# A change to a kernel

A Trainium2 kernel in Tile. Each change is traced through the code before it is run; then its result is given, and at the end why.

## The inputs

The reference program's inputs, by name, type and shape:

~~~text
x: float32 [64, 256, 128]
adj: float32 [256, 256]
L0_gnn_w3_w: float32 [128, 256]
L0_gnn_w3_b: float32 [128]
L0_gnn_u3_w: float32 [128, 128]
L0_gnn_u3_b: float32 [128]
L0_gnn_w4_w: float32 [128, 256]
L0_gnn_w4_b: float32 [128]
L0_gnn_w5_w: float32 [128, 256]
L0_gnn_w5_b: float32 [128]
L0_gnn_u5_w: float32 [128, 128]
L0_gnn_u5_b: float32 [128]
L1_gnn_Theta1: float32 [640, 128]
L1_gnn_bias: float32 [128]
L2_gnn_weight: float32 [128, 128]
L2_gnn_bias: float32 [128]
L3_gnn_b_lin: float32 [256]
L3_gnn_a: float32 [256]
~~~

## The kernel

This version passes the check below.

~~~python
from contextlib import ExitStack
import concourse.bass as bass
import concourse.tile as tile
from concourse import mybir
from concourse.masks import make_identity
from concourse._compat import with_exitstack
F32 = mybir.dt.float32
AF = mybir.ActivationFunctionType
OP = mybir.AluOpType
AX = mybir.AxisListType
PSUM = bass.MemoryType.PSUM
P = 128
NB = 2
STEPS = 5
LN_EPS = 1e-5
NORM_EPS = 1e-12
ALPHA = 0.2
PE, DVE, ACT, POOL = ENGINES = (mybir.EngineType.PE, mybir.EngineType.DVE, mybir.EngineType.Activation, mybir.EngineType.Pool)
SLOTS = 64
@with_exitstack
def kernel_body(
    ctx: ExitStack,
    tc: tile.TileContext,
    x: bass.AP,
    adj: bass.AP,
    w3_w: bass.AP,
    w3_b: bass.AP,
    u3_w: bass.AP,
    u3_b: bass.AP,
    w4_w: bass.AP,
    w4_b: bass.AP,
    w5_w: bass.AP,
    w5_b: bass.AP,
    u5_w: bass.AP,
    u5_b: bass.AP,
    theta: bass.AP,
    l1_bias: bass.AP,
    l2_weight: bass.AP,
    l2_bias: bass.AP,
    b_lin: bass.AP,
    a_vec: bass.AP,
    out: bass.AP,
):
    nc = tc.nc
    B, N, D = x.shape
    NC = N // P
    NPAIR = B // NB
    E = b_lin.shape[0]
    NE = E // P
    const = ctx.enter_context(tc.tile_pool(name="const", bufs=1))
    work = ctx.enter_context(tc.tile_pool(name="work", bufs=2))
    relu_pool = ctx.enter_context(tc.tile_pool(name="relu", bufs=3))
    psum = ctx.enter_context(tc.tile_pool(name="psum", bufs=1, space=PSUM))
    banks = [psum.tile([P, NB * N], F32, name=f"bank{k}") for k in range(8)]
    s2v = banks[:2]
    s2p = banks[2].rearrange("p (b n) -> p b n", b=NB)
    pes = banks[3:5]
    clock = dict.fromkeys((PE, DVE, ACT, POOL), 0.0)
    SEEN = {PE: 0.25, DVE: 0.14, ACT: 0.18, POOL: 0.13}
    behind = [0.0]
    def ran(engine, us, *after):
        start = max(clock[engine], 0.0, *after)
        if engine == ACT:
            behind[0] = max(0.0, behind[0] - (start - clock[ACT])) + 0.024 * us
        clock[engine] = start + us
        return clock[engine] + SEEN[engine] + (behind[0] if engine == ACT else 0.0)
    spare = [[b, 0.0] for b in banks[5:]]
    def take():
        spare.sort(key=lambda b: b[1])
        return spare.pop(0)
    def by_feature(b):
        return b.rearrange("p (b n) -> p b n", b=NB)
    def by_token(b):
        return b.rearrange("p (b c n) -> p b c n", b=NB, c=NC)
    def bank(shape, name):
        spare.append(spare.pop(0))
        return spare[-1][0][:, :shape[1]]
    last, done = {}, [0]
    def in_order():
        traced = nc.cur_bb.bb.instructions
        for ins in traced[done[0]:]:
            if ins.engine not in ENGINES:
                continue
            if ins.engine in last:
                tc.add_manual_dep(ins, last[ins.engine],
                                  mybir.DependencyInfo(mybir.DependencyClass.NoSync, mybir.DependencyReason.DATA),
                                  reason="program order")
            last[ins.engine] = ins.name
        done[0] = len(traced)
    XIN = {}
    def load_x(p):
        if p >= NPAIR:
            return
        XIN[p] = work.tile([P, NB, NC, D], F32, name="xin", bufs=2)
        for b in range(NB):
            nc.sync.dma_start(XIN[p][:, b], x[p * NB + b].rearrange("(c p) d -> p c d", p=P))
    load_x(0)
    ident = const.tile([P, P], F32, name="ident")
    make_identity(nc, ident)
    minus_half = const.tile([P, NB * NC], F32, name="minus_half")
    nc.vector.memset(minus_half, -0.5)
    adj_n = const.tile([P, NC, N], F32, name="adj_n")
    nc.sync.dma_start(adj_n, adj.rearrange("(c p) m -> p c m", p=P))
    adj_t = const.tile([P, NC, N], F32, name="adj_t")
    adj_ti = const.tile([P, NC, N], F32, name="adj_ti")
    for c in range(NC):
        pt = bank([P, N], "pt")
        for k in range(NC):
            nc.tensor.transpose(pt[:, k * P:(k + 1) * P], adj_n[:, k, c * P:(c + 1) * P], ident)
        nc.vector.tensor_copy(adj_t[:, c, :], pt)
        nc.vector.tensor_copy(adj_ti[:, c, :], adj_t[:, c, :])
        nc.vector.tensor_add(adj_ti[:, c, c * P:(c + 1) * P], adj_t[:, c, c * P:(c + 1) * P], ident)
    adj_2 = const.tile([P, NC, N], F32, name="adj_2")
    for c in range(NC):
        pt = bank([P, N], "pt")
        for k in range(NC):
            nc.tensor.matmul(pt, adj_t[:, k, c * P:(c + 1) * P], adj_n[:, k, :], start=(k == 0), stop=(k == NC - 1))
        nc.vector.tensor_scalar(adj_2[:, c, :], pt, 2.0, None, op0=OP.mult)
    def load_transposed(w, name, scale=None):
        cols = w.shape[1]
        raw = work.tile([P, 2 * D], F32, name="w_raw", tag="short", bufs=12)
        nc.scalar.dma_start(raw[:, :cols], w)
        src = raw[:, :D]
        if cols == 2 * D:
            s = work.tile([P, D], F32, name="w_sum", tag="short", bufs=12)
            nc.vector.tensor_add(s, raw[:, :D], raw[:, D:])
            src = s
        pt = bank([P, P], "pt")
        nc.tensor.transpose(pt, src, ident)
        t = const.tile([P, P], F32, name=name)
        if scale is None:
            nc.vector.tensor_copy(t, pt)
        else:
            nc.vector.tensor_scalar(t, pt, scale, None, op0=OP.mult)
        return t
    w3t = load_transposed(w3_w, "w3t")
    u3t = load_transposed(u3_w, "u3t")
    w4t = load_transposed(w4_w, "w4t")
    w34 = const.tile([P, P], F32, name="w34")
    nc.vector.tensor_sub(w34, w3t, w4t)
    w5t = load_transposed(w5_w, "w5t")
    u5t = load_transposed(u5_w, "u5t", scale=0.5)
    braw = const.tile([P, 5], F32, name="braw")
    for k, v in enumerate((w3_b, w4_b, w5_b, u3_b, u5_b)):
        nc.scalar.dma_start(braw[:, k:k + 1], v.rearrange("(p o) -> p o", o=1))
    gate_b = const.tile([P, 3], F32, name="gate_b")
    nc.vector.tensor_add(gate_b[:, 0:1], braw[:, 0:1], braw[:, 3:4])
    nc.vector.tensor_add(gate_b[:, 1:2], braw[:, 1:2], braw[:, 3:4])
    nc.vector.tensor_add(gate_b[:, 2:3], braw[:, 2:3], braw[:, 4:5])
    nc.vector.tensor_scalar(gate_b[:, 0:2], gate_b[:, 0:2], 0.5, None, op0=OP.mult)
    bz, br, bh = gate_b[:, 0:1], gate_b[:, 1:2], gate_b[:, 2:3]
    th_raw = const.tile([P, 5, D], F32, name="th_raw")
    nc.scalar.dma_start(th_raw, theta.rearrange("(k f) o -> f k o", f=P))
    th = const.tile([P, 3, D], F32, name="th")
    nc.vector.tensor_add(th[:, 1:3, :], th_raw[:, 1:3, :], th_raw[:, 3:5, :])
    nc.vector.tensor_sub(th[:, 0, :], th_raw[:, 0, :], th[:, 2, :])
    w2 = const.tile([P, D], F32, name="w2")
    nc.scalar.dma_start(w2, l2_weight)
    def load_row(v, name):
        t = const.tile([P, D], F32, name=name)
        nc.scalar.dma_start(t, bass.AP(tensor=v.tensor, offset=v.offset, ap=[[0, P], [1, D]]))
        return t
    bias1 = load_row(l1_bias, "bias1")
    bias2 = load_row(l2_bias, "bias2")
    blin = const.tile([P, NE], F32, name="blin")
    acol = const.tile([P, NE], F32, name="acol")
    for k in range(NE):
        nc.scalar.dma_start(blin[:, k:k + 1], b_lin[k * P:(k + 1) * P].rearrange("(p o) -> p o", o=1))
        nc.scalar.dma_start(acol[:, k:k + 1], a_vec[k * P:(k + 1) * P].rearrange("(p o) -> p o", o=1))
    win = const.tile([P, NE, 63], F32, name="win")
    nc.vector.memset(win, 0.0)
    win_n = const.tile([P, NE, 63], F32, name="win_n")
    nc.vector.memset(win_n, 0.0)
    w2n = const.tile([P, N], F32, name="w2n")
    nc.vector.tensor_scalar(w2n, adj_t[:, 1, :], -1.0, None, op0=OP.mult)
    a_rep = work.tile([P, NE, P], F32, name="a_rep", tag="short", bufs=12)
    nc.vector.memset(a_rep, 1.0)
    for k in range(NE):
        nc.vector.tensor_scalar(win[:, k, 31:32], acol[:, k:k + 1], 1.0 - ALPHA, None, op0=OP.mult)
        nc.vector.tensor_scalar(win_n[:, k, 31:32], acol[:, k:k + 1], ALPHA - 1.0, None, op0=OP.mult)
        nc.vector.tensor_scalar(a_rep[:, k, :], a_rep[:, k, :], acol[:, k:k + 1], None, op0=OP.mult)
    pt = bank([P, P], "pt")
    for k in range(NE):
        nc.tensor.matmul(pt, adj_n[:, k, P:2 * P], a_rep[:, k, :], start=(k == 0), stop=(k == NE - 1))
    g2 = const.tile([P, P], F32, name="g2")
    nc.vector.tensor_scalar(g2, pt, ALPHA, None, op0=OP.mult)
    def inverse_root(t, op, value):
        nc.gpsimd.tensor_scalar(t, t, value, None, op0=op)
        nc.gpsimd.tensor_tensor(t, t, minus_half, op=OP.pow)
    def side_by_side(o, w, t, start=True, stop=True):
        for g in range(0, P, 32):
            nc.tensor.matmul(o[g:g + 32], w[:, g:g + 32], t, start=start, stop=stop, skip_group_check=True)
    def flat(t):
        return t.rearrange("p b n -> p (b n)")
    def project(pp, w, t, start=True, stop=True):
        side_by_side(pp, w, flat(t), start, stop)
    def mix_nodes(pm, h, a):
        pm = by_feature(pm)
        for b in range(NB):
            for c in range(NC):
                side_by_side(pm[:, b, :], h[:, b, c, :], a[:, c, :], c == 0, c == NC - 1)
    def to_feature(pt, h):
        pt = by_token(pt)
        for b in range(NB):
            for c in range(NC):
                nc.tensor.transpose(pt[:, b, c, :], h[:, b, c, :], ident)
    def to_token(pt, ht):
        pt = by_token(pt)
        for b in range(NB):
            for c in range(NC):
                nc.tensor.transpose(pt[:, b, c, :], ht[:, b, c * P:(c + 1) * P], ident)
    def project_token(pp, pairs):
        pp = by_token(pp)
        for b in range(NB):
            for c in range(NC):
                for k, (t, w) in enumerate(pairs):
                    side_by_side(pp[:, b, c, :], t[:, b, c * P:(c + 1) * P], w, k == 0, k == len(pairs) - 1)
    def feat(name, **kw):
        return work.tile([P, NB, N], F32, name=name, **kw)
    def tok(name, **kw):
        return work.tile([P, NB, NC, D], F32, name=name, **kw)
    def rows_of(t):
        return t.rearrange("p b c d -> p (b c) d")
    SHORT = dict(tag="short", bufs=12)
    PROJECT, MIX, TURN, PRODUCT, PRODUCTS = 0.86, 1.74, 0.69, 0.88, 2.64
    COPY, BIASED, TANH, ELEMENTS = 0.48, 0.58, 0.57, 0.61
    def norm(src, since, h):
        stats = work.tile([P, NB * NC, 6], F32, name="stats")
        mv = work.tile([P, NB * NC, 2], F32, name="mv")
        s, h = rows_of(src), rows_of(h)
        yield DVE, since
        for k in range(NB * NC):
            nc.vector.bn_stats(stats[:, k, :], s[:, k, :])
        for k in range(NB * NC):
            nc.vector.bn_aggr(mv[:, k, :], stats[:, k, :])
        nc.vector.tensor_scalar(mv[:, :, 0], mv[:, :, 0], -1.0, None, op0=OP.mult)
        t = ran(DVE, 1.12, since)
        yield POOL, t
        inverse_root(mv[:, :, 1], OP.add, LN_EPS)
        nc.gpsimd.tensor_mul(mv[:, :, 0], mv[:, :, 0], mv[:, :, 1])
        t = ran(POOL, 1.4, t)
        yield ACT, t
        for k in range(NB * NC):
            nc.scalar.activation(h[:, k, :], s[:, k, :], AF.Relu, bias=mv[:, k, 0:1], scale=mv[:, k, 1:2])
        return ran(ACT, 1.54, t)
    def copied(name, bank, t):
        c = feat(name, **(SHORT if name not in KEPT else KEPT[name]))
        nc.scalar.copy(c, by_feature(bank[0]))
        t = ran(ACT, COPY, t)
        spare.append([bank[0], t])
        return c, t
    KEPT = {"hT": dict(bufs=4), "hT3": {}, "s2n": {}, "lin": {}}
    READY = {}
    def front(p):
        x0 = XIN.pop(p)
        h = tok("h", **SHORT)
        t = yield from norm(x0, 0.0, h)
        yield PE, t, 1
        b = take()
        to_feature(b[0], h)
        t_h = t
        t = ran(PE, TURN, t, b[1])
        yield ACT, t
        hT, t_hT = copied("hT", b, t)
        for step in range(STEPS):
            yield PE, t_h, 1
            b = take()
            mix_nodes(b[0], h, adj_t)
            t = ran(PE, MIX, t_h, b[1])
            yield ACT, t
            mT, t_m = copied("mT", b, t)
            yield PE, t_m, 1
            pr = take()
            project(pr[0], u3t, hT, stop=False)
            project(pr[0], w4t, mT, start=False)
            t = ran(PE, 2 * PROJECT, t_m, t_hT, pr[1])
            yield ACT, t, 1
            r = take()
            nc.scalar.activation(r[0], pr[0], AF.Tanh, bias=br, scale=0.5)
            t = ran(ACT, TANH, t, r[1])
            yield DVE, t
            rh = feat("rh", **SHORT)
            nc.vector.scalar_tensor_tensor(rh, by_feature(r[0]), 1.0, hT, op0=OP.add, op1=OP.mult)
            t_rh = ran(DVE, ELEMENTS, t)
            spare.append([r[0], t_rh])
            yield PE, t_rh, 1
            project(pr[0], w34, mT, start=False)
            t_z = ran(PE, PROJECT, t)
            pv = take()
            project(pv[0], w5t, mT, stop=False)
            project(pv[0], u5t, rh, start=False)
            t = ran(PE, 2 * PROJECT, t_rh, pv[1])
            yield ACT, t_z
            nc.scalar.activation(pr[0], pr[0], AF.Tanh, bias=bz, scale=0.5)
            t_z = ran(ACT, TANH, t_z)
            yield ACT, t
            nc.scalar.activation(pv[0], pv[0], AF.Tanh, bias=bh, scale=1.0)
            t = ran(ACT, TANH, t)
            yield DVE, t
            d = feat("d", **SHORT)
            nc.vector.tensor_sub(d, by_feature(pv[0]), hT)
            t = ran(DVE, ELEMENTS, t)
            spare.append([pv[0], t])
            yield DVE, max(t_z, clock[DVE])
            nc.vector.scalar_tensor_tensor(by_feature(pr[0]), by_feature(pr[0]), 1.0, d, op0=OP.add, op1=OP.mult)
            ran(DVE, ELEMENTS, t_z)
            yield DVE, clock[DVE]
            hT_new = feat("hT", bufs=4)
            nc.vector.scalar_tensor_tensor(hT_new, by_feature(pr[0]), 0.5, hT, op0=OP.mult, op1=OP.add)
            hT = hT_new
            t_hT = ran(DVE, ELEMENTS)
            spare.append([pr[0], t_hT])
            yield PE, t_hT, 1
            b = take()
            to_token(b[0], hT)
            t = ran(PE, TURN, t_hT, b[1])
            if step < STEPS - 1:
                yield ACT, t
                h = tok("h", **SHORT)
                nc.scalar.copy(h, by_token(b[0]))
                t_h = ran(ACT, COPY, t)
                spare.append([b[0], t_h])
        yield DVE, t
        x1 = tok("x1")
        nc.vector.tensor_add(x1, x0, by_token(b[0]))
        t = ran(DVE, ELEMENTS, t)
        spare.append([b[0], t])
        h = tok("h", **SHORT)
        t_h = yield from norm(x1, t, h)
        yield PE, t_h, 1
        b = take()
        mix_nodes(b[0], h, adj_n)
        t = ran(PE, MIX, t_h, b[1])
        yield ACT, t
        c1T, t_c = copied("c1T", b, t)
        yield PE, t_h, 1
        b = take()
        to_feature(b[0], h)
        t = ran(PE, TURN, t_h, b[1])
        yield ACT, t
        hT, t = copied("hT", b, t)
        yield PE, t_h, 1
        b = take()
        mix_nodes(b[0], h, adj_2)
        t = ran(PE, MIX, t_h, b[1])
        yield ACT, t
        c2T, t = copied("c2T", b, t)
        yield PE, t, 1
        po = take()
        project_token(po[0], [(hT, th[:, 0, :]), (c1T, th[:, 1, :]), (c2T, th[:, 2, :])])
        t = ran(PE, PRODUCTS, t, po[1])
        yield DVE, t
        pt = rows_of(by_token(po[0]))
        nc.vector.tensor_add(pt, pt, bias1.unsqueeze(1).to_broadcast([P, NB * NC, D]))
        ran(DVE, ELEMENTS, t)
        yield DVE, clock[DVE]
        x2 = tok("x2")
        nc.vector.scalar_tensor_tensor(x2, by_token(po[0]), 0.0, x1, op0=OP.max, op1=OP.add)
        t = ran(DVE, ELEMENTS)
        spare.append([po[0], t])
        h = tok("h", **SHORT)
        t = yield from norm(x2, t, h)
        yield PE, t, 1
        b = take()
        mix_nodes(b[0], h, adj_ti)
        t = ran(PE, MIX, t, b[1])
        yield ACT, t
        yT, t = copied("yT", b, t)
        yield PE, t, 1
        po = take()
        project_token(po[0], [(yT, w2)])
        t = ran(PE, PRODUCT, t, po[1])
        yield DVE, t
        pt = rows_of(by_token(po[0]))
        nc.vector.tensor_add(pt, pt, bias2.unsqueeze(1).to_broadcast([P, NB * NC, D]))
        t = ran(DVE, ELEMENTS, t)
        yield ACT, t
        sq = tok("sq", **SHORT)
        nc.scalar.square(sq, by_token(po[0]))
        t = ran(ACT, COPY, t)
        yield DVE, t
        rn = work.tile([P, NB * NC], F32, name="rn")
        nc.vector.tensor_reduce(rn, rows_of(sq), AX.X, OP.add)
        t = ran(DVE, ELEMENTS, t)
        yield POOL, t
        inverse_root(rn, OP.max, NORM_EPS * NORM_EPS)
        t = ran(POOL, 1.25, t)
        yield DVE, t, 0, lambda: p < 2 or (p - 2, NC - 1) in TAILED
        x3 = tok("x3")
        for k in range(NB * NC):
            nc.vector.scalar_tensor_tensor(rows_of(x3)[:, k], pt[:, k], rn[:, k:k + 1], rows_of(x2)[:, k],
                                           op0=OP.mult, op1=OP.add)
        t = ran(DVE, 1.04, t)
        spare.append([po[0], t])
        h3 = tok("h3")
        t = yield from norm(x3, t, h3)
        yield PE, t, 1
        b = take()
        to_feature(b[0], h3)
        t = ran(PE, TURN, t, b[1])
        yield ACT, t
        hT, t_hT = copied("hT3", b, t)
        s2a = s2v[p % 2]
        yield PE, max(t_hT, t_s2v[p % 2])
        project(s2a, w2n[:, 0:P], hT)
        t_s2a = ran(PE, PROJECT, t_hT, t_s2v[p % 2])
        yield ACT, t_s2a
        s2c = feat("s2c")
        nc.scalar.copy(s2c, by_feature(s2a))
        t_s2c = t_s2a = ran(ACT, COPY, t_s2a)
        yield PE, t_hT, 1
        b = take()
        project(b[0], g2, hT)
        t = ran(PE, PROJECT, t_hT, b[1])
        yield ACT, t
        lin, t_lin = copied("lin", b, t)
        yield PE, t_hT, 1
        b = take()
        project(b[0], w2n[:, P:2 * P], hT)
        t = ran(PE, PROJECT, t_hT, b[1])
        yield ACT, t
        s2n, t_2 = copied("s2n", b, t)
        yield PE, t_hT, 1
        b = take()
        project(b[0], adj_t[:, 0, P:2 * P], hT)
        t = ran(PE, PROJECT, t_hT, b[1])
        yield ACT, t
        s1b = feat("s1b")
        nc.scalar.activation(s1b, by_feature(b[0]), AF.Identity, bias=blin[:, 1:2], scale=1.0)
        t_b = ran(ACT, BIASED, t)
        spare.append([b[0], t_b])
        yield PE, t_hT, 1
        b = take()
        project(b[0], adj_t[:, 0, 0:P], hT)
        t = ran(PE, PROJECT, t_hT, b[1])
        yield ACT, t
        s1a = feat("s1a")
        nc.scalar.activation(s1a, by_feature(b[0]), AF.Identity, bias=blin[:, 0:1], scale=1.0)
        t_n = ran(ACT, BIASED, t)
        spare.append([b[0], t_n])
        READY[p] = dict(x3=x3, h3=h3, hT=hT, s1=(s1a, s1b), s2a=by_feature(s2a), s2c=s2c, s2n=s2n, lin=lin, t_lin=t_lin,
                        since=(max(t_n, t_s2a, t_s2c), max(t_b, t_2)))
    def tail(p, ic, pe, since, x3, h3):
        yield DVE, since
        sc = feat("sc", **SHORT)
        nc.vector.tensor_add(sc, by_feature(pe), adj_n[:, ic, :].unsqueeze(1).to_broadcast([P, NB, N]))
        t = t_pe[p * NC + ic] = ran(DVE, ELEMENTS, since)
        ops = READY[p]
        yield POOL, max(t, ops["t_lin"])
        nc.gpsimd.tensor_add(sc, sc, ops["lin"])
        t = ran(POOL, 1.05, t, ops["t_lin"])
        yield DVE, t
        nmx = work.tile([P, NB], F32, name="nmx")
        nc.vector.tensor_reduce(nmx, sc, AX.X, OP.max, negate=True)
        t = ran(DVE, ELEMENTS, t)
        yield ACT, t
        sums = work.tile([P, NB], F32, name="sums")
        for b in range(NB):
            nc.scalar.activation(sc[:, b, :], sc[:, b, :], AF.Exp, bias=nmx[:, b:b + 1], scale=1.0,
                                 accum_out=sums[:, b:b + 1])
        t_s = ran(ACT, 1.0, t)
        yield PE, t_s, 1
        b = take()
        to_token(b[0], sc)
        t = ran(PE, TURN, t_s, b[1])
        yield ACT, t
        wT = tok("wT", **SHORT)
        nc.scalar.mul(wT, by_token(b[0]), 0.5)
        t = ran(ACT, COPY, t)
        spare.append([b[0], t])
        yield PE, t, 1
        b = take()
        po = b[0][:, :NB * D].rearrange("p (b d) -> p b d", b=NB)
        for k in range(NB):
            for c in range(NC):
                side_by_side(po[:, k, :], wT[:, k, c, :], h3[:, k, c, :], c == 0, c == NC - 1)
        t = ran(PE, PRODUCT, t, b[1])
        yield DVE, t_s
        rs = work.tile([P, NB], F32, name="rs")
        nc.vector.reciprocal(rs, sums)
        t_s = ran(DVE, 0.08, t_s)
        yield ACT, max(t, t_s)
        o = work.tile([P, NB, D], F32, name="o")
        for k in range(NB):
            nc.scalar.activation(o[:, k, :], po[:, k, :], AF.Tanh, scale=rs[:, k:k + 1])
        t = ran(ACT, 0.5, t, t_s)
        spare.append([b[0], t])
        yield POOL, t
        nc.gpsimd.tensor_scalar(o, o, 0.5, 0.5, op0=OP.mult, op1=OP.add)
        nc.gpsimd.tensor_add(o, o, x3[:, :, ic, :])
        ran(POOL, 1.1, t)
        nc.sync.dma_start(out[p * NB:(p + 1) * NB, ic * P:(ic + 1) * P, :].rearrange("b p d -> p b d"), o)
        TAILED.add((p, ic))
    NSLOT = NPAIR * SLOTS
    tiles = [[relu_pool.tile([P, 4, NB, N], F32, name=f"rl{k}", bufs=1), 0.0] for k in range(13)]
    MOST = {DVE: 8, ACT: 3, POOL: 2}
    held = dict.fromkeys(MOST, 0)
    following = [0, 0]
    begun = {}
    made = []
    left = {}
    t_pe = {}
    LAG = 2
    t_s2v = [0.0, 0.0]
    TAILED = set()
    def where(n):
        return n // SLOTS, n % SLOTS // 32, n % 32
    def half(e):
        return 0 if e == DVE or e == ACT and following[0] <= following[1] - LAG else 1
    def tile_ready(e):
        if e in begun:
            return 0.0
        n = following[half(e)]
        if n >= NSLOT or n // SLOTS not in READY or held[e] == MOST[e] or not tiles:
            return None
        return max(READY[n // SLOTS]["since"][half(e)], min(t[1] for t in tiles))
    def work_on_tile(e):
        if e not in begun:
            k = half(e)
            tiles.sort(key=lambda t: t[1])
            begun[e] = [following[k], k, *tiles.pop(0), 0]
            following[k] += 1
            held[e] += 1
        n, k, t, free, part = begun[e]
        p, ic, r = where(n)
        ops = READY[p]
        i0 = ic * P + r
        since = max(ops["since"][k], free)
        if e == DVE:
            whole = [P, 4, NB, N]
            rows = ops["s1"][0][:, :, i0:i0 + 97:32].rearrange("p b g -> p g b").unsqueeze(3)
            nc.vector.tensor_tensor(t, rows.to_broadcast(whole), ops["s2a"].unsqueeze(1).to_broadcast(whole), op=OP.min)
            done = ran(DVE, 2.2, since)
            t_s2v[p % 2] = done
            parts = 1
        elif e == ACT:
            if k and "s2p" not in ops:
                ops["s2p"] = s2p
                nc.scalar.copy(s2p, ops["s2n"])
                ran(ACT, COPY, since)
            parts = 2
            for g in (2 * part, 2 * part + 1):
                for b in range(NB):
                    i = i0 + g * 32
                    nc.scalar.activation(t[:, g, b, :], (s2p if k else ops["s2c"])[:, b, :], AF.Relu,
                                         bias=ops["s1"][k][:, b, i:i + 1], scale=-1.0)
            done = ran(ACT, 1.43 if k else 1.6, since)
        else:
            parts = 4
            for b in range(NB):
                i = i0 + part * 32
                nc.gpsimd.tensor_scalar(t[:, part, b, :], ops["s2n"][:, b, :], ops["s1"][1][:, b, i:i + 1], None, op0=OP.min)
            done = ran(POOL, 1.8, since)
        begun[e][4] += 1
        if part + 1 == parts:
            del begun[e]
            made.append((done, n, k, t, e))
    def score_ready():
        best = None
        for tile_ in made:
            p, ic, _ = where(tile_[1])
            block = p * NC + ic
            since = tile_[0]
            if block not in left:
                if block >= 2 and block - 2 not in t_pe:
                    continue
                since = max(since, t_pe.get(block - 2, 0.0))
            if best is None or since < best[0]:
                best = since, tile_
        return best
    scored = [0]
    def score(tile_):
        since, n, k, t, e = tile_
        p, ic, r = where(n)
        block = p * NC + ic
        pe = pes[block % 2]
        first = block not in left
        if first:
            left[block] = 64
        made.remove(tile_)
        left[block] -= 1
        w = win if e == ACT else win_n
        for g in range(4):
            nc.tensor.matmul(pe[g * 32:(g + 1) * 32, :], w[:, k, 31 - r:63 - r], flat(t[:, g]),
                             start=first, stop=(left[block] == 0), skip_group_check=True)
        free = ran(PE, PROJECT, since, t_pe.get(block - 2, 0.0))
        tiles.append([t, free])
        held[e] -= 1
        scored[0] += 1
        if left[block] == 0:
            begin((p, ic), tail(p, ic, pe, free, READY[p]["x3"], READY[p]["h3"]))
    CHAINS = {}
    STEPS_OF_FRONT, SPREAD, AHEAD = 109, 1.7, 2
    begun_fronts = [0]
    def begin(key, steps):
        CHAINS[key] = [steps, next(steps), 0]
    def begin_front():
        p = begun_fronts[0]
        load_x(p + 1)
        begin(p, front(p))
        begun_fronts[0] += 1
    def chain_ready(key, e):
        engine, since, bank, gate = (*CHAINS[key][1], 0, None)[:4] if len(CHAINS[key][1]) < 4 else CHAINS[key][1]
        if engine != e or bank and not spare or gate and not gate():
            return None
        if not isinstance(key, tuple) and key > 0 and spare:
            due = STEPS_OF_FRONT * (scored[0] / (2 * SLOTS) - (key - 2)) / SPREAD
            if CHAINS[key][2] > due + AHEAD:
                return None
        return max(since, min(b[1] for b in spare)) if bank else since
    def advance(key):
        chain = CHAINS[key]
        chain[1] = next(chain[0], None)
        chain[2] += 1
        if chain[1] is None:
            del CHAINS[key]
    in_order()
    now = dict.fromkeys(clock, 0.0)
    for e in clock:
        clock[e] = 0.0
    while scored[0] < 2 * NSLOT or CHAINS:
        while begun_fronts[0] < NPAIR and begun_fronts[0] < 2 + (scored[0] + 2 * SLOTS - 1) // (2 * SLOTS):
            begin_front()
        e = min(now, key=now.get)
        todo = []
        for key in CHAINS:
            since = chain_ready(key, e)
            if since is not None:
                todo.append((since, (0, key) if isinstance(key, tuple) else (1, key), key))
        if e == PE:
            best = score_ready()
            if best:
                todo.append((best[0], (2,), best[1]))
        else:
            since = tile_ready(e)
            if since is not None:
                todo.append((since, (2,), None))
        ready = [x for x in todo if x[0] <= now[e] + 0.05]
        if ready:
            _, (rank, *_), what = min(ready, key=lambda x: x[1])
            if rank < 2:
                advance(what)
            elif e == PE:
                score(what)
            else:
                work_on_tile(e)
            in_order()
            now[e] = max(now[e], clock[e])
        else:
            later = [x[0] for x in todo] + [t for t in now.values() if t > now[e]]
            now[e] = min(later) if later else now[e] + 1.0
    in_order()
_INS = ['x', 'adj', 'L0_gnn_w3_w', 'L0_gnn_w3_b', 'L0_gnn_u3_w', 'L0_gnn_u3_b', 'L0_gnn_w4_w', 'L0_gnn_w4_b',
        'L0_gnn_w5_w', 'L0_gnn_w5_b', 'L0_gnn_u5_w', 'L0_gnn_u5_b', 'L1_gnn_Theta1', 'L1_gnn_bias',
        'L2_gnn_weight', 'L2_gnn_bias', 'L3_gnn_b_lin', 'L3_gnn_a']
_OUTS = [((64, 256, 128), 'float32')]
def kernel(**inputs):
    import numpy as _np
    import concourse.bacc as _bacc
    import concourse.tile as _tile
    from concourse import mybir as _mybir
    from concourse.bass_utils import run_bass_kernel_spmd as _run
    nc = _bacc.Bacc("TRN2", target_bir_lowering=False, num_devices=1)
    arrays, args = {}, []
    for name in _INS:
        a = _np.ascontiguousarray(inputs[name])
        arrays[f"in_{name}_dram"] = a
        args.append(nc.dram_tensor(f"in_{name}_dram", a.shape, _mybir.dt.from_np(a.dtype), kind="ExternalInput").ap())
    for i, (shape, dtype) in enumerate(_OUTS):
        dt = _mybir.dt.from_np(_np.dtype(dtype))
        args.append(nc.dram_tensor(f"out_{i}_dram", shape, dt, kind="ExternalOutput").ap())
    with _tile.TileContext(nc) as tc:
        kernel_body(tc, *args)
    r = _run(nc, [arrays], core_ids=[0])
    got = tuple(r.results[0][f"out_{i}_dram"] for i in range(len(_OUTS)))
    return got[0]
~~~

## The check

Each version is built for the chip and then run in the instruction-level simulator with its race detector on. The run must end, and the outputs must be finite and agree with the reference within bounds. A version can fail by a data race, a semaphore race, a deadlock, NaN or inf, wrong values, a read of memory that it has not written, or a refusal by the build. The simulator fills memory that was never written with NaN and refuses most reads of bytes that still belong to an earlier tile. Tile gives a tile its slot at its first write; tiles of one tag take their slots in the order in which the code first writes them, while other ready work may be reordered; a deadlock over slots is found when the kernel is built. The race detector takes semaphore waits and drains, with what follows from them, as order. Queue order serves between TensorE's matmuls and transposes, except in the row-tile case below; on another engine it does not order a compute instruction's write after an earlier compute instruction's read, whatever the distance. It also counts as data races, when nothing orders them, two engines on one PSUM bank and 32-partition quadrant, reads included; two matmuls from different row tiles of one tiling mode into one bank and quadrant; and two Pool instructions in which different Q7 cores both read or both write the same 16 partitions, the cores being counted from each operand's start partition. A wait on an engine's compute instruction covers its earlier compute instructions. Most reads of SBUF or PSUM bytes last written under another tensor's name are refused, padding included.

## Change 1, to the kernel above

~~~diff
--- before.py
+++ after.py
@@ -51,11 +51,13 @@
     work = ctx.enter_context(tc.tile_pool(name="work", bufs=2))
     relu_pool = ctx.enter_context(tc.tile_pool(name="relu", bufs=3))
     psum = ctx.enter_context(tc.tile_pool(name="psum", bufs=1, space=PSUM))
+    dram = ctx.enter_context(tc.tile_pool(name="dram", bufs=4, space=bass.MemoryType.DRAM))
     banks = [psum.tile([P, NB * N], F32, name=f"bank{k}") for k in range(8)]
     s2v = banks[:2]
     s2p = banks[2].rearrange("p (b n) -> p b n", b=NB)
     pes = banks[3:5]
     clock = dict.fromkeys((PE, DVE, ACT, POOL), 0.0)
+    queue = [0.0]
     SEEN = {PE: 0.25, DVE: 0.14, ACT: 0.18, POOL: 0.13}
     behind = [0.0]
     def ran(engine, us, *after):
@@ -64,6 +66,9 @@
             behind[0] = max(0.0, behind[0] - (start - clock[ACT])) + 0.024 * us
         clock[engine] = start + us
         return clock[engine] + SEEN[engine] + (behind[0] if engine == ACT else 0.0)
+    def moved(since):
+        queue[0] = max(queue[0], since) + 0.5
+        return queue[0] + 2.2
     spare = [[b, 0.0] for b in banks[5:]]
     def take():
         spare.sort(key=lambda b: b[1])
@@ -95,6 +100,7 @@
         for b in range(NB):
             nc.sync.dma_start(XIN[p][:, b], x[p * NB + b].rearrange("(c p) d -> p c d", p=P))
     load_x(0)
+    load_x(1)
     ident = const.tile([P, P], F32, name="ident")
     make_identity(nc, ident)
     minus_half = const.tile([P, NB * NC], F32, name="minus_half")
@@ -110,6 +116,13 @@
         nc.vector.tensor_copy(adj_t[:, c, :], pt)
         nc.vector.tensor_copy(adj_ti[:, c, :], adj_t[:, c, :])
         nc.vector.tensor_add(adj_ti[:, c, c * P:(c + 1) * P], adj_t[:, c, c * P:(c + 1) * P], ident)
+    adj_p = const.tile([P, NC, N], F32, name="adj_p")
+    places = const.tile([P, P], F32, name="places")
+    nc.vector.tensor_copy(places.rearrange("p (i c) -> p i c", c=4), ident.rearrange("p (c i) -> p i c", c=4))
+    for c in range(NC):
+        pt = bank([P, N], "pt")
+        nc.tensor.matmul(pt, places, adj_t[:, c, :])
+        nc.vector.tensor_copy(adj_p[:, c, :], pt)
     adj_2 = const.tile([P, NC, N], F32, name="adj_2")
     for c in range(NC):
         pt = bank([P, N], "pt")
@@ -199,6 +212,25 @@
         for b in range(NB):
             for c in range(NC):
                 side_by_side(pm[:, b, :], h[:, b, c, :], a[:, c, :], c == 0, c == NC - 1)
+    def mix_turned(pm, h, a):
+        pm = by_feature(pm)
+        for b in range(NB):
+            for c in range(NC):
+                for g in range(4):
+                    nc.tensor.matmul(pm[g * 32:(g + 1) * 32, b, :], h[:, g, b * NC + c, :], a[:, c, :],
+                                     start=(c == 0), stop=(c == NC - 1), skip_group_check=True)
+    t_turn = [0.0]
+    def turned(ht, since):
+        yield DVE, max(since, t_turn[0])
+        blocks = work.tile([P, 4, NB * NC, 32], F32, name="blocks", bufs=1)
+        nc.vector.transpose(blocks, flat(ht).rearrange("p (m c j) -> p c m j", c=4, j=32))
+        t = ran(DVE, ELEMENTS, since)
+        moves = dram.tile([P, 4 * P], F32, name="moves")
+        nc.sync.dma_start(moves, blocks.rearrange("p c m j -> p (c m j)"))
+        t_turn[0] = moved(t)
+        h = work.tile([P, 4, NB * NC, 32], F32, name="h_turned", **SHORT)
+        nc.sync.dma_start(h.rearrange("p a m j -> p a (m j)"), moves.rearrange("(a i) (c x) -> (i c) a x", a=4, c=4))
+        return h, moved(t_turn[0])
     def to_feature(pt, h):
         pt = by_token(pt)
         for b in range(NB):
@@ -265,7 +297,10 @@
         for step in range(STEPS):
             yield PE, t_h, 1
             b = take()
-            mix_nodes(b[0], h, adj_t)
+            if step > 0 and p >= 2:
+                mix_turned(b[0], h, adj_p)
+            else:
+                mix_nodes(b[0], h, adj_t)
             t = ran(PE, MIX, t_h, b[1])
             yield ACT, t
             mT, t_m = copied("mT", b, t)
@@ -310,6 +345,9 @@
             hT = hT_new
             t_hT = ran(DVE, ELEMENTS)
             spare.append([pr[0], t_hT])
+            if step < STEPS - 1 and p >= 2:
+                h, t_h = yield from turned(hT, t_hT)
+                continue
             yield PE, t_hT, 1
             b = take()
             to_token(b[0], hT)
@@ -325,6 +363,7 @@
         nc.vector.tensor_add(x1, x0, by_token(b[0]))
         t = ran(DVE, ELEMENTS, t)
         spare.append([b[0], t])
+        load_x(p + 2)
         h = tok("h", **SHORT)
         t_h = yield from norm(x1, t, h)
         yield PE, t_h, 1
@@ -596,7 +635,6 @@
         CHAINS[key] = [steps, next(steps), 0]
     def begin_front():
         p = begun_fronts[0]
-        load_x(p + 1)
         begin(p, front(p))
         begun_fronts[0] += 1
     def chain_ready(key, e):
@@ -616,6 +654,7 @@
             del CHAINS[key]
     in_order()
     now = dict.fromkeys(clock, 0.0)
+    queue[0] = 0.0
     for e in clock:
         clock[e] = 0.0
     while scored[0] < 2 * NSLOT or CHAINS:
~~~

### Trace

1. The hunks, in order:
 - A DRAM pool `dram` is added with `bufs=4`.
 - `queue` and `moved` are Python time estimates only.
 - `load_x(1)` joins the setup.
 - The constants `adj_p` [128,2,256] and `places` [128,128] are added; both matmuls go through `bank`.
 - `mix_turned` and `turned` add `blocks` (bufs=1), `moves` in DRAM, and `h_turned` in tag `short`.
 - `front` uses them for `step > 0 and p >= 2`, with a `continue` that skips `to_token` and the ACT copy.
 - `load_x(p + 2)` follows the `x1` add, and `load_x(p + 1)` leaves `begin_front`.
 - `queue[0]` is reset before the main loop.

2. Space per partition, in bytes, with 32-byte padding and `NE` = 2.
 - `const`: ident 512, minus_half 32, four adjacency tiles 8192, six weights 3072, braw and gate_b 64, th_raw 2560, th 1536, w2 512, two biases 1024, blin and acol 64, two windows 1024, w2n 1024, g2 512. That is 20128. `adj_p` 2048 and `places` 512 make 22688.
 - `work`: xin 4096, short 24576, stats and mv 256, hT 8192, hT3/s2n/lin 12288, x1/x2/x3/h3 16384, rn 64, s2c/s1a/s1b 12288, nmx/sums/rs 192, o 2048, blocks 2048. That is 82432.
 - `relu`: 13 × 8192 = 106496.
 - The total is 211616. The Trainium skill's SBUF page gives 224 − 16 KiB, about 208 KiB, which is 212992. About 1.3 KiB remains, so it fits, narrowly. PSUM gains no tile.

3. Is `adj_p` the right permutation? `places` gets `ident` viewed `"p (c i) -> p i c"`, so places[p, 4i+c] = 1 exactly when p = 32c+i. The matmul gives pt[4i+c, n] = adj_t[32c+i, n]. For q = 0, 1, 4, 127 the source rows are 0, 32, 1, 127. All of `places` is written before the matmul reads it, and `pt` is written over its 256 columns before the copy. The call omits `start`/`stop`; the language's plain matmul form also omits them, as a single product.

4. What does the DVE transpose produce? The flat index of `hT` is m·128 + c·32 + j, with m = b·2 + node chunk. The input view has shape [128,4,4,32] in c, m, j order. The skill's Vector page says DVE transposes independent 32×32 blocks. Hence blocks[32a+j, c, m, i] = hT[32a+i, m·128+32c+j]. Both operands are SBUF, start at partition 0, and have three free dims with innermost runs of 32. Whether the builder limits this operand's rank is not printed; nothing shown forbids it.

5. Does the DRAM trip match? The store writes moves[32a+j, 128c+32m+i], all 128 × 512 elements. The load view `"(a i) (c x) -> (i c) a x"` has strides 512 for i and 128 for c, so (i c) merges into one step of 128 and count 128. Thus h[4j+c, a, m, i] = hT[32a+i, m·128+32c+j]. Check q = 5: j = 1, c = 1, token 33; `adj_p` row 5 is adj_t row 33. Check q = 127: j = 31, c = 3, token 127, which also agrees. The SBUF side of both DMAs keeps the partitions in dim 0, and the rows do not run past the tensor. `h_turned` is written whole, 4 × 128 elements on each partition.

6. Does `mix_turned` compute the old sum? For g, b and c, lhsT `h[:, g, b * NC + c, :]` is [128,32], rhs is [128,256], and the output is quadrant g, 256 columns at b. Summed over q and c this equals `mix_nodes`. `start=(c == 0)` for b = 1 clears the bits of quadrant g in the bank, but the b = 0 group there has already ended after c = 1, so only finished data sits under cleared bits. All lhsT span K = 128, so there is a single row tile.

7. Are the accesses ordered? The store reads `blocks` after the transpose; the load reads `moves` after the store. The skill's DMA page says two DMAs on one queue are not ordered, so a completion wait is needed. `moves` is a pool tile, so its read-after-write is a tracked dependency and gets one. The next `blocks` write needs its single slot back, released by the store, which is traced in the same advance. `moved` and `t_turn` only steer the trace order, so a wrong estimate cannot remove a wait.

8. Is `XIN` present when `front(p)` pops it? Setup loads 0 and 1. Front p starts only when (scored + 127)//128 ≥ p − 1, that is scored ≥ 128(p−2) + 1. Front 2 needs 1, front 3 needs 129, front 31 needs 3713. Since a pair yields 128 tiles, that needs READY[p−2], whose front has passed `load_x(p)`. The key exists. At p = 30 and 31 `load_x` returns early.

9. Can the two `xin` slots deadlock? `load_x(p + 2)` is traced after the `x1` add, the last read of `x0`. At most two such tiles are unfinished, whichever front goes first. No slot waits on a later-traced read.

10. Can `short` run out? A front holds at most about three (`h`, `c1T`, `c2T`). `h_turned` replaces the old token copy one for one and dies at the next mix. Two fronts give about six, and tails add `sc` and `wT` each, within 12 for the two or three tails that can overlap. A load that waits for a slot could hold the sync queue. The `o` stores share the queue; with a slot free the case does not arise. `hT` still holds two per front, in four slots.

11. Control flow: `continue` covers steps 0 to 3, so step 4 still sets `b` and `t` for the `x1` add. `turned` yields pairs, which `chain_ready` pads to four. Four fewer yields per front change only pacing; `due` can reach about 128 against 105, so no stall. The removed ACT copy had itself returned the bank to `spare`; the `turned` path takes no bank, so nothing is lost.

12. Weighing: the permutations agree, the DRAM trip is a tracked dependency, and slots and keys hold. The riskiest access is the load from `moves` right after its store on the same queue, closed by the tile dependency on `moves = dram.tile(...)`. The remaining doubts are the narrow SBUF margin and the rank of the transpose operand. The forecast is a pass.

Verdict before the run: it passes the check (chance of passing: 79 in 100).

### Result

The version passed the check. It also gave the right result on a Trainium2 chip.

## Why change 1 passed

A near version was refused by the build:

~~~text
AssertionError: matmul: the stationary operand (lhsT) lowers to [[512, 128], [1, 32], [32, 4]], which must be a [K, M] pattern with exactly one free dimension (got 3 dims including the partition dim); slice or rearrange lhsT so its free dims merge (the compiler back end: "RHS AP can only have one free dimension")
  line 712, in kernel: kernel_body(tc, *args)
  line 123, in kernel_body: nc.tensor.matmul(pt[:, k * P:(k + 1) * P],
~~~

From that version to this one:

~~~diff
--- before.py
+++ after.py
@@ -118,9 +118,9 @@
         nc.vector.tensor_add(adj_ti[:, c, c * P:(c + 1) * P], adj_t[:, c, c * P:(c + 1) * P], ident)
     adj_p = const.tile([P, NC, N], F32, name="adj_p")
+    places = const.tile([P, P], F32, name="places")
+    nc.vector.tensor_copy(places.rearrange("p (i c) -> p i c", c=4), ident.rearrange("p (c i) -> p i c", c=4))
     for c in range(NC):
         pt = bank([P, N], "pt")
-        for k in range(NC):
-            nc.tensor.matmul(pt[:, k * P:(k + 1) * P],
-                             adj_n[:, k, c * P:(c + 1) * P].rearrange("p (c i) -> p i c", c=4), ident)
+        nc.tensor.matmul(pt, places, adj_t[:, c, :])
         nc.vector.tensor_copy(adj_p[:, c, :], pt)
     adj_2 = const.tile([P, NC, N], F32, name="adj_2")
@@ -226,9 +226,9 @@
         nc.vector.transpose(blocks, flat(ht).rearrange("p (m c j) -> p c m j", c=4, j=32))
         t = ran(DVE, ELEMENTS, since)
-        places = dram.tile([P, 4 * P], F32, name="places")
-        nc.sync.dma_start(places, blocks.rearrange("p c m j -> p (c m j)"))
+        moves = dram.tile([P, 4 * P], F32, name="moves")
+        nc.sync.dma_start(moves, blocks.rearrange("p c m j -> p (c m j)"))
         t_turn[0] = moved(t)
         h = work.tile([P, 4, NB * NC, 32], F32, name="h_turned", **SHORT)
-        nc.sync.dma_start(h.rearrange("p a m j -> p a (m j)"), places.rearrange("(a i) (c x) -> (i c) a x", a=4, c=4))
+        nc.sync.dma_start(h.rearrange("p a m j -> p a (m j)"), moves.rearrange("(a i) (c x) -> (i c) a x", a=4, c=4))
         return h, moved(t_turn[0])
     def to_feature(pt, h):
~~~

`turned` leaves token 32c+i of each chunk on partition 4i+c, so `mix_turned` is right only if the rows of `adj_p` stand in that same order, and some instruction must permute them. The place that could break most easily is how that permutation reaches the PE.

The passing lines first build a permutation matrix on the DVE, in `nc.vector.tensor_copy(places.rearrange("p (i c) -> p i c", c=4), ident.rearrange("p (c i) -> p i c", c=4))`. There, a stepped pattern with two free dims is read by a copy and written out densely. The matmul `nc.tensor.matmul(pt, places, adj_t[:, c, :])` then takes `places` whole, with one free dim of 128 for the stationary operand. With places[p, 4i+c] = 1 at p = 32c+i, row 4i+c of `pt` is row 32c+i of `adj_t`.

The near version put the permuted view into lhsT itself: `adj_n[:, k, c * P:(c + 1) * P].rearrange("p (c i) -> p i c", c=4)`. Its free dims, [1, 32] and [32, 4], do not merge, and the build refused it. The rule, one free dim for lhsT, comes from the message. The other new lhsT, `h[:, g, b * NC + c, :]`, is a run of 32 and also meets it.

The trace in hindsight. Steps 3 to 6 decided it: the order of `places`, the block transpose, the DRAM trip and the sum in `mix_turned` agree, and step 7 gives the wait between store and load. Recounted, the space total of 211616 bytes, the front starts at 1, 129 and 3713 and the 105 remaining steps hold. Step 1 is inexact: its condition `step > 0 and p >= 2` holds for `mix_turned` only, while `turned` runs for `step < STEPS - 1 and p >= 2`, that is steps 0 to 3, as step 11 has it.

Step 3 left a gap: it proved the values of `places` but did not test lhsT for the one-free-dim rule, the risk that the near version met. The result settles the doubts about the rank of the transpose operand (step 4) and the SBUF margin (step 2), and shows no slot deadlock, which step 10 argued from approximate counts.

To carry over. When a permuted operand is added to a matmul, work out the lowered free dims of the stationary operand: dims that do not merge into one are refused, while a DVE copy into a dense tile beforehand keeps the permutation legal.
